# A change to a kernel

A Trainium2 kernel in raw Bass. Each change is traced through the code before it is run; then its result is given, and at the end why.

## The inputs

From the reference program:

~~~python
kernel_name = 'mk_conv_preact_d4_conv_nchw16_r4_758e38'
~~~

The reference program's inputs, by name, type and shape:

~~~text
x: float32 [8, 16, 128, 128]
L0_conv_weights: float32 [16, 16, 3, 3]
L0_conv_biases: float32 [16]
L2_conv_weight: float32 [16, 16, 3, 3]
L3_conv_K: float32 [3, 3, 16, 16]
~~~

## The kernel

This version passes the check below. Parts that the changes do not touch are left out, as marked.

~~~python
import concourse.bass as bass
import numpy as np
from concourse import mybir
from contextlib import ExitStack
B, C, H, W = 8, 16, 128, 128
G = 8
GC = C // G
EPS = 1e-5
TAPS = 3
WIN = 8
OUT_ROWS = WIN - TAPS + 1
NBLK = -(-H // OUT_ROWS)
LAST_ROW = H + 1 - WIN
OP = OUT_ROWS * C
FULL = (NBLK - 1) * OUT_ROWS
SPLIT_G = [(0, 4), (4, 4), (8, 4), (12, 4), (16, 4), (20, 2)]
NG = len(SPLIT_G)
WN = TAPS * OP
NMAT = 4
ROUNDS = C // (2 * NMAT)
NCHK = C // NMAT
STEPS = 5
K_IDENT = 0
K_SEL = K_IDENT + 128
K_RES = K_SEL + 128
K_TAP = K_RES + WN
K_HOT = K_TAP + TAPS * OUT_ROWS
K_EDGE = K_HOT + G
K_SHARE = K_EDGE + 4
K_ALL = K_SHARE + 4
def window_row(k):
    return OUT_ROWS * k - 1 if k < NBLK - 1 else LAST_ROW
# ... lines 33 to 35 left out
    row, ch = q // C, q % C
# ... lines 37 to 61 left out
def at(per, b, n=0):
    return b * per + n
def wait(eng, sem, value):
    if isinstance(value, int) and value <= 0:
        return
    eng.wait_ge(sem, value)
def build(nc, x, w0, b0, w2, w3, consts, y, rows_dram):
    f32, f32r = mybir.dt.float32, mybir.dt.float32r
    ALU, ACT, AX = mybir.AluOpType, mybir.ActivationFunctionType, mybir.AxisListType
    ctx = ExitStack()
    with ctx:
        def sb(name, shape, dt=f32):
            return ctx.enter_context(nc.sbuf_tensor(name, shape, dt))
        def pb(name, shape):
            return ctx.enter_context(nc.psum_tensor(name, shape, f32))
        def sem(name):
            return ctx.enter_context(nc.semaphore(name))
# ... lines 79 to 123 left out
            def __init__(self, name, own, host):
                self.name, self.base = name, own.base
                self.win, self.d, self.out, self.w, self.scaled = host.win, host.d, host.out, host.w, host.scaled
                self.col = sb(f"col_{name}", [128, 16])
                self.mv = sb(f"mv_{name}", [128, 2, 2])
                self.bn = sb(f"bn_{name}", [128, NBLK // 3 + 1, 6])
                self.s_stat, self.s_sum, self.s_ve, self.s_sd = own.s_stat, own.s_sum, own.s_ve, own.s_sd
                self.s_fix, self.s_w, self.s_dh, self.s_dl = own.s_fix, own.s_w, own.s_dh, own.s_dl
                self.s_acc, self.s_out, self.s_chain = own.s_acc, own.s_out, own.s_chain
# ... lines 133 to 139 left out
        DN = sb("DN", [H, C, W])
# ... lines 141 to 144 left out
        pick = sb("pick", [128, 2, G])
        E, X, XX, S, T0 = ([sb(f"{n}{s}", [128, NMAT, 128]) for s in range(2)]
                           for n in ("E", "X", "XX", "S", "T"))
        V = [sb(f"V{ch}", [128, NMAT, 128]) for ch in range(NCHK)]
        U = [sb(f"U{ch}", [128, NMAT, 128]) for ch in range(NCHK)]
# ... lines 150 to 154 left out
        conv_ps = [pb(f"conv_ps{i}", [128, 4, W]) for i in range(2)]
        R_ps = [pb(f"R_ps{s}", [128, NMAT, 128]) for s in range(2)]
        V_ps = [pb(f"V_ps{s}", [128, NMAT, 128]) for s in range(2)]
        win_ps = pb("win_ps", [128, 512])
# ... lines 159 to 179 left out
        s_Vp = sem("V_product")
        s_R = sem("powers_copied")
        s_TW = sem("T_copied")
        s_V = sem("V_ready")
        s_pair = sem("x_plus_xx_ready")
        s_S = sem("S_ready")
        s_Y = sem("Y_ready")
# ... lines 187 to 199 left out
        SP_X, POOL_X = (0, 1, 2, 5), (3, 4)
        SP_ROWS, POOL_ROWS = (0, 2, 3, 5), (1, 4)
        SP_Y, POOL_Y = (0, 2, 4, 5), (1, 3)
        def windows_of(groups):
            return sum(SPLIT_G[g][1] for g in groups)
# ... lines 205 to 210 left out
        def x1_moved(b):
            return at(16 * n_x1, b, -16 * n_x1_pool * (1 if isinstance(b, int) and b == 1 else 2))
        def load_x(eng, b, g):
            second = isinstance(b, int) and b == 1
            win = (cA1 if second else cA).win
            by_sp, by_pool = (s_xsp1, s_xpool1) if second else (s_xsp, cA.s_win)
            if second:
                eng.wait_ge(s_zero, 2)
            else:
                wait(eng, cA.s_dl, at(NG, b - 1, g + 1))
            k0, kn = SPLIT_G[g]
            for k in range(k0, k0 + kn):
                h0 = window_row(k)
                lo, hi = max(h0, 0), min(h0 + WIN, H)
                eng.dma_start(win[(lo - h0) * C:(hi - h0) * C, k, :],
                              x[bass.ds(b, 1), :, lo:hi, :].rearrange("b c h w -> (b h) c w"))\
                    .then_inc(by_sp if g in SP_X else by_pool, 16)
# ... lines 228 to 241 left out
        def store_x2(sp, b, ch):
            if ch == 0:
                wait(sp, cC.s_win, at(16 * n_x2, b))
            sp.wait_ge(s_x2, at(NCHK, b, ch + 1))
            cs = slice(NMAT * ch, NMAT * (ch + 1))
            sp.dma_start(rows_dram[1:H + 1, cs, :], x2[:, cs, :]).then_inc(s_xs, 16)
        def store_x2_edges(sp, b):
            sp.wait_ge(s_x2, at(NCHK, b, NCHK))
            sp.dma_start(rows_dram[0:1, :, :], x2[H - 1:H, :, :]).then_inc(s_xs, 16)
            sp.dma_start(rows_dram[H + 1:H + 2, :, :], x2[0:1, :, :]).then_inc(s_xs, 16)
# ... lines 252 to 259 left out
            def windows(first_row, n):
                return bass.AP(tensor=rows_dram.tensor, offset=rows_dram.offset + first_row * C * W,
                               ap=[[W, WIN * C], [OUT_ROWS * C * W, n], [1, W]])
# ... lines 263 to 265 left out
        def windows_from_windows(sp, b):
            sp.wait_ge(cC.s_out, at(NG, b, NG))
            wait(sp, cD.s_dl, at(NG, b))
            o, w, last = cC.out, cD.win, NBLK - 1
            above = window_row(last) - OUT_ROWS * (last - 1)
            below = OUT_ROWS * last - (LAST_ROW + 1)
            sp.dma_start(w[C:C + OP, :, :], o[:, :, :]).then_inc(cD.s_win, 16)
            sp.dma_start(w[0:C, 1:last, :], o[OP - C:OP, 0:last - 1, :]).then_inc(cD.s_win, 16)
            sp.dma_start(w[0:C, last, :], o[above * C:(above + 1) * C, last - 1, :]).then_inc(cD.s_win, 16)
            sp.dma_start(w[(WIN - 1) * C:, 0:last - 1, :], o[0:C, 1:last, :]).then_inc(cD.s_win, 16)
            sp.dma_start(w[(WIN - 1) * C:, last - 1, :], o[below * C:(below + 1) * C, last, :])\
                .then_inc(cD.s_win, 16)
        TAIL = [(k0, k1, min(k1 // SPLIT_G[0][1] + 1, NG)) for k0, k1 in ((0, 9), (9, 18), (18, NBLK))]
# ... lines 279 to 296 left out
            def rows(lo, hi):
                return y[bass.ds(b, 1), :, lo:hi, :].rearrange("b c h w -> (b h) c w")
# ... lines 299 to 310 left out
        def newton(dve, link, inv, ve, sd, t1, t2):
            link(dve.reciprocal(t1, sd))
            link(dve.tensor_tensor(t2, t1, t1, ALU.mult))
            link(dve.tensor_tensor(t2, t2, ve, ALU.mult))
            link(dve.tensor_scalar(t2, t2, -0.5, 1.5, ALU.mult, ALU.add))
            link(dve.tensor_tensor(inv, t1, t2, ALU.mult))
        class Chain:
            def __init__(self, eng, s, per, b, done=0):
                self.eng, self.s, self.per, self.b, self.n = eng, s, per, b, done
            def __call__(self, ins):
                self.n += 1
                ins.then_inc(self.s, 1)
                self.eng.wait_ge(self.s, at(self.per, self.b, self.n))
        MEAN, NEG, VE, SD, T1, T2, INV, OUTB, DEV, ADD, SPARE, PART, SUM = 0, 1, 2, 3, 4, 5, 6, 7, 8, 10, 12, 13, 14
        def col(c, j, n=1, rows=128):
            return c.col[0:rows, j:j + n]
        NWIN_1, NWIN_2, NWIN_3 = 3, 8, 5
        NWIN = NWIN_1 + NWIN_2 + NWIN_3 + 2
        def is_tail(c, b):
            return c is cD and isinstance(b, int) and b == B - 1
        def shares(dve, link, c, b, main, last):
            rows, j = (OP, 2) if is_tail(c, b) else (128, 0)
            link(dve.tensor_tensor(col(c, PART, rows=rows), last, share[0:rows, j + 1:j + 2], ALU.mult))
            dve.scalar_tensor_tensor(col(c, SUM, rows=rows), main, share[0:rows, j:j + 1],
                                     col(c, PART, rows=rows), ALU.mult, ALU.add).then_inc(c.s_stat, 1)
        def win_stats_1(dve, c, b, *parts):
            n, last = (n_x3 if c is cD else n_x), NBLK // 3
            tail = is_tail(c, b)
            rows, src = (OP, cC.out) if tail else (128, c.win)
            for part in parts:
                turn = b if c is cD or (isinstance(b, int) and b == 0) else b - 1
                if c is cA1 and part < 2:
                    dve.wait_ge(*((s_xsp1, 16 * n_xs_sp), (s_xpool1, 16 * n))[part])
                elif c is cA and part == 0:
                    dve.wait_ge(s_xsp, at(16 * n_xs_sp, turn, 16 * n_xs_sp))
                elif not tail and c is not cA1 and part == (1 if c is cA else 0):
                    dve.wait_ge(c.s_win, at(16 * n, turn, 16 * n))
                for j in (range(3), range(3, 6), range(6, last))[part]:
                    if tail:
                        dve.wait_ge(cC.s_out, at(NG, b, (3 * j + 2) // SPLIT_G[0][1] + 1))
                    dve.bn_stats(c.bn[0:rows, j, :], src[:, 3 * j:3 * j + 3, :])
                if part == 2:
                    link = Chain(dve, c.s_chain, NWIN, b)
                    link(dve.bn_stats(c.bn[0:rows, last, :], src[:, NBLK - 1, :]))
                    dve.memset(col(c, SPARE), 0.0)
                    dve.bn_aggr(c.mv[0:rows, 0, :], c.bn[0:rows, 0:last, :])
                    link(dve.bn_aggr(c.mv[0:rows, 1, :], c.bn[0:rows, last, :]))
                    shares(dve, link, c, b, c.mv[0:rows, 0, 0:1], c.mv[0:rows, 1, 0:1])
                    assert link.n == NWIN_1
        def win_stats_2(dve, c, b):
# ... lines 361 to 366 left out
            link(dve.tensor_tensor(dev2, dev2, dev2, ALU.mult))
            link(dve.tensor_tensor(dev2, dev2, c.mv[0:rows, :, 1], ALU.add))
            shares(dve, link, c, b, col(c, DEV, rows=rows), col(c, DEV + 1, rows=rows))
            link(dve.tensor_scalar(col(c, ADD, 2), edge_drop, col(c, MEAN), None, ALU.mult))
# ... lines 371 to 373 left out
            first = dve.tensor_scalar(c.win[:, 0, :], c.win[:, 0, :], edge_keep[:, 0:1], col(c, ADD),
                                      ALU.mult, ALU.add)
            if is_tail(c, b):
                first.then_inc(s_first, 1)
            if c is not cD:
                link(dve.tensor_tensor(col(c, OUTB, rows=OP), col(c, MEAN, rows=OP), bias[:, :], ALU.add))
            else:
                link(dve.tensor_copy(col(c, OUTB), col(c, MEAN)))
# ... lines 382 to 387 left out
        def last_window(dve, c):
            return dve.tensor_scalar(c.win[:, NBLK - 1, :], c.win[:, NBLK - 1, :], edge_keep[:, 1:2],
                                     col(c, ADD + 1), ALU.mult, ALU.add)
        def win_ve(dve, c, b):
            dve.wait_ge(c.s_sum, at(2, b, 2))
            dve.tensor_scalar(col(c, VE), win_ps[:, 1:2], EPS, None, ALU.add).then_inc(c.s_ve, 1)
        def win_stats_3(dve, c, b, ve=True):
            link = Chain(dve, c.s_chain, NWIN, b, NWIN_1 + NWIN_2)
            if ve:
                win_ve(dve, c, b)
            dve.wait_ge(c.s_sd, at(1, b, 1))
            newton(dve, link, col(c, INV), col(c, VE), col(c, SD), col(c, T1), col(c, T2))
        def win_weights(dve, c, b):
            conv_weights(dve, Chain(dve, c.s_chain, NWIN, b, NWIN - 2), c, b, col(c, INV))
        def conv_weights(dve, link, c, b, inv):
            if c is not cA1:
                wait(dve, c.s_acc, at(NG, b))
            if c is cC and isinstance(b, int) and b == 0:
                dve.wait_ge(cA.s_acc, 2 * NG)
            link(dve.scalar_tensor_tensor(c.scaled[:, :], c.base[:, :], inv, residual, ALU.mult, ALU.add))
            link(dve.tensor_copy(c.w[:, 0, :], c.scaled[:, :]))
            dve.tensor_tensor(c.w[:, 1, :], c.scaled[:, :], c.w[:, 0, :].bitcast(f32), ALU.subtract)\
                .then_inc(c.s_w, 1)
        def low_parts(dve, c, b, g):
            k0, kn = SPLIT_G[g]
            dve.wait_ge(c.s_dh, at(NG, b, g + 1))
            dve.scalar_tensor_tensor(c.d[:, 1, k0:k0 + kn, 1:W + 1], c.win[:, k0:k0 + kn, :], col(c, MEAN),
                                     c.d[:, 0, k0:k0 + kn, 1:W + 1].bitcast(f32),
                                     ALU.subtract, ALU.subtract).then_inc(c.s_dl, 1)
# ... lines 417 to 441 left out
        def win_mean(pe, c, b):
            rows = OP if is_tail(c, b) else 128
            pe.wait_ge(c.s_stat, at(2, b, 1))
            pe.matmul(win_ps[:, 0:1], same_group[0:rows, :], col(c, SUM, rows=rows), start=True, stop=True)\
                .then_inc(c.s_sum, 1)
        def win_var(pe, c, b):
            rows = OP if is_tail(c, b) else 128
            pe.wait_ge(c.s_stat, at(2, b, 2))
            pe.matmul(win_ps[:, 1:2], same_group[0:rows, :], col(c, SUM, rows=rows), start=True, stop=True)\
                .then_inc(c.s_sum, 1)
        NROW = 4 + 5
        def row_stats_1(dve, rows, s_bn, half):
            st = stB if s_bn is sB_bn else stC
            for g in range(half * G // 2, (half + 1) * G // 2):
                ins = dve.bn_stats(st[:, g, :], rows[:, GC * g:GC * (g + 1), :])
            if half == 1:
                ins.then_inc(s_bn, 1)
        def row_stats_2(dve, link, s_bn, s_sum, t, b):
# ... lines 460 to 463 left out
            dve.wait_ge(s_sum, at(2, b, 1))
            link(dve.tensor_reduce(mean, ps[:, 0:2 * G].rearrange("p (g a) -> p g a", a=2), AX.X, ALU.add))
            d, sq = dev[:, 0, :], dev[:, 1, :]
            link(dve.tensor_tensor(d.rearrange("p (g a) -> p g a", a=2),
                                   halves[:, :, 1].rearrange("p (g a) -> p g a", a=2),
                                   mean.unsqueeze(2).broadcast_to([128, G, 2]), ALU.subtract))
            link(dve.scalar_tensor_tensor(sq, d, float(GC * W // 2), d, ALU.mult, ALU.mult))
            dve.tensor_tensor(sq, sq, halves[:, :, 2], ALU.add).then_inc(s_bn, 1)
        def row_stats_3(dve, link, s_sum, s_ve, t, b):
            dve.wait_ge(s_sum, at(2, b, 2))
            ps = row_ps if s_sum is sB_sum else win_ps[:, 128:256]
            link(dve.tensor_reduce(t[:, 4, :], ps[:, 2 * G:4 * G].rearrange("p (g a) -> p g a", a=2),
                                   AX.X, ALU.add))
            dve.tensor_scalar(t[:, 2, :], t[:, 4, :], EPS, None, ALU.add).then_inc(s_ve, 1)
        def row_stats_4(dve, link, s_sd, t, b):
            dve.wait_ge(s_sd, at(1, b, 1))
            newton(dve, link, t[:, 1, :], t[:, 2, :], t[:, 3, :], t[:, 4, :], t[:, 5, :])
        def row_tiles(s_bn):
            return (stB, devB, row_ps) if s_bn is sB_bn else (stC, devC, win_ps[:, 128:256])
        def row_mean(pe, s_bn, s_sum, b):
            st, dev, ps = row_tiles(s_bn)
            pe.wait_ge(s_bn, at(2, b, 1))
            pe.matmul(ps[:, 0:2 * G], ones_mean[:, :],
                      st[:, :, :].rearrange("p g (a t) -> p (g a) t", t=3)[:, :, 1],
                      start=True, stop=True).then_inc(s_sum, 1)
        def row_var(pe, s_bn, s_sum, b):
            st, dev, ps = row_tiles(s_bn)
            pe.wait_ge(s_bn, at(2, b, 2))
            pe.matmul(ps[:, 2 * G:4 * G], ones_var[:, :], dev[:, 1, :], start=True, stop=True)\
                .then_inc(s_sum, 1)
# ... lines 494 to 529 left out
            act.activation(c.out[:, k0:k0 + kn, 0:wn], conv_ps[g % 2][0:OP, 0:kn, 0:wn], ACT.Identity,
                           bias=col(c, OUTB, rows=OP)).then_inc(c.s_out, 1)
        def copy_column(pool, out, in_):
            p, *n = out.shape
            ones = ones_all[0:p, 0:int(np.prod(n))]
            if len(n) == 3:
                ones = ones.rearrange("p (a k o) -> p a k o", a=n[0], o=1)
            else:
                ones = ones.unsqueeze(2)
            return pool.tensor_tensor(out, in_, ones, ALU.mult)
        def y_column(pool, i):
            pool.wait_ge(cC.s_out, at(NG, i, NG))
            wait(pool, s_y, at(16 * n_y, i))
            copy_column(pool, cD.out[:, :, W - 1:W], cC.out[:, :, W - 1:W]).then_inc(s_ycol, 1)
        per_P = 4 * NCHK
        T_ps = [V_ps[0], V_ps[1], conv_ps[0], conv_ps[1]]
        P_X, P_XX, P_UU, P_P = 0, 1, 2, 3
        V_V, V_U, V_T, V_Z = 0, 1, 2, 3
        C_X, C_XX, C_U, C_UU = 0, 1, 2, 3
        def nth(r, k, s):
            return 8 * r + 2 * k + s + 1
        def sp_cycle(sp, i, prev, nxt, nxt2):
            if prev:
                windows_from_windows(sp, i - 1)
            if prev and nxt2:
                for g in SP_X:
                    load_x(sp, i + 2, g)
            store_x2(sp, i, 0)
            store_x2(sp, i, 1)
            if nxt:
                for g in range(NG):
                    if prev or g not in POOL_ROWS:
                        rows_from_windows(sp, i + 1, g)
            store_x2(sp, i, 2)
            store_x2(sp, i, 3)
            store_x2_edges(sp, i)
            for g in range(NG):
                load_x2(sp, i, g)
            if prev:
                store_y(sp, i - 1)
        def pe_gram(pe, b, ch):
            s = ch % 2
            if ch >= 2:
                pe.wait_ge(s_W, at(NCHK, b, s + 1))
            for m in range(NMAT):
                ins = pe.matmul(R_ps[s][:, m, :], DN[:, NMAT * ch + m, :], DN[:, NMAT * ch + m, :],
                                start=True, stop=True)
            ins.then_inc(s_Gr, 1)
        def pe_norms(pe, b, prev, nxt):
            wait(pe, s_x2, at(NCHK, b))
            for ch in range(NCHK):
                if ch == NCHK - 1:
                    pe_gram(pe, b, 0)
                pe.wait_ge(s_DN, at(NCHK, b, ch + 1))
                if ch >= 2:
                    if isinstance(b, int) and b < 2:
                        pe.wait_ge(cA.s_out, at(NG, 1, NG + ch - 3))
                    else:
                        pe.wait_ge(cD.s_out, at(NG, b - 2, NG + ch - 3))
                for m in range(NMAT):
                    ins = pe.transpose(T_ps[ch][:, m, :], DN[:, NMAT * ch + m, :], ident)
                ins.then_inc(s_T, 1)
            pe_gram(pe, b, 1)
            for g in range(NG):
                if nxt and prev and g == 1:
                    win_mean(pe, cA, b + 1)
                if prev:
                    conv_group(pe, cC, b - 1, g, None, True)
                if g == 2:
                    pe.wait_ge(s_abs, at(1, b, 1))
                    pe.transpose(row_ps[0:2 * C, 128:256], sums[:, :, :].rearrange("p a c -> p (a c)"), ident)\
                        .then_inc(s_nT, 1)
                if g == 3:
                    pe.wait_ge(s_dg, at(1, b, 1))
                    pe.matmul(row_ps[:, 256:256 + 2 * C], ones_all[0:2 * C, :], diag[:, :],
                              start=True, stop=True).then_inc(s_nB, 1)
        def mm4(pe, out, left, right):
            for m in range(NMAT):
                ins = pe.matmul(out[:, m, :], left[:, m, :], right[:, m, :], start=True, stop=True)
            return ins
        def pe_V(pe, b, r, s):
            ch = 2 * r + s
            pe.wait_ge(s_V0s, at(NCHK, b, ch + 1))
            if r == 0:
                pe.wait_ge(s_V0, at(NCHK, b, ch + 1))
            else:
                pe.wait_ge(s_x2, at(NCHK, b, ch - 1))
            mm4(pe, V_ps[s], E[s], U[ch]).then_inc(s_Vp, 1)
        def pe_T(pe, b, r, s):
            ch = 2 * r + s
            pe.wait_ge(s_S, at(NCHK, b, ch + 1))
            mm4(pe, V_ps[s], S[s], V[ch]).then_inc(s_Vp, 1)
        def pe_P(pe, b, r, s):
            ch = 2 * r + s
            pe.wait_ge(s_R, at(per_P, b, nth(r, C_UU, s)))
            pe.wait_ge(s_Y, at(NCHK, b, ch + 1))
            mm4(pe, R_ps[s], X[s], XX[s]).then_inc(s_Rp, 1)
        def pe_Z(pe, b, r, s):
            ch = 2 * r + s
            pe.wait_ge(s_W, at(NCHK, b, ch + 1))
            pe.wait_ge(s_TW, at(NCHK, b, ch + 1))
            mm4(pe, V_ps[s], XX[s], T0[s]).then_inc(s_Vp, 1)
        def pe_round(pe, b, r, beside=None):
            for s in range(2):
                pe.wait_ge(s_R0, at(NCHK, b, 2 * r + s + 1))
                mm4(pe, R_ps[s], E[s], E[s]).then_inc(s_Rp, 1)
            pe_V(pe, b, r, 0)
            pe_V(pe, b, r, 1)
            for s in range(2):
                pe.wait_ge(s_R, at(per_P, b, nth(r, C_X, s)))
                mm4(pe, R_ps[s], X[s], X[s]).then_inc(s_Rp, 1)
            for s in range(2):
                pe.wait_ge(s_R, at(per_P, b, nth(r, C_XX, s)))
                pe.wait_ge(s_V, at(NCHK, b, 2 * r + s + 1))
                mm4(pe, V_ps[s], X[s], XX[s]).then_inc(s_Vp, 1)
            for s in range(2):
                pe.wait_ge(s_R, at(per_P, b, nth(r, C_U, s)))
                mm4(pe, R_ps[s], E[s], E[s]).then_inc(s_Rp, 1)
            pe_T(pe, b, r, 0)
            pe_P(pe, b, r, 0)
            pe_P(pe, b, r, 1)
            pe_T(pe, b, r, 1)
            if beside:
                beside()
            pe_Z(pe, b, r, 0)
            if r + 1 < ROUNDS:
                pe_gram(pe, b, 2)
            pe_Z(pe, b, r, 1)
            if r + 1 < ROUNDS:
                pe_gram(pe, b, 3)
        def pe_cycle(pe, i, prev, nxt, nxt2):
            pe_norms(pe, i, prev, nxt)
            if nxt and prev:
                win_var(pe, cA, i + 1)
            pe_round(pe, i, 0)
            for g in range(NG):
                if prev and nxt:
                    conv_group(pe, cA, i + 1, g, (cC, i - 1))
                if prev and nxt and g == 2:
                    win_mean(pe, cD, i - 1)
                if prev and nxt and g == 4:
                    win_var(pe, cD, i - 1)
            def last_window_stats():
                win_mean(pe, cD, i - 1)
                win_var(pe, cD, i - 1)
            pe_round(pe, i, 1, None if nxt else last_window_stats)
            for g in range(NG):
                if nxt and (g == 2 if prev else g == 0):
                    row_mean(pe, sB_bn, sB_sum, i + 1)
                if prev:
                    conv_group(pe, cD, i - 1, g, (cA, i + 1) if nxt else (cC, i - 1))
                if g == 2:
                    row_mean(pe, sC_bn, sC_sum, i)
                if nxt and g == 3:
                    row_var(pe, sB_bn, sB_sum, i + 1)
                if g == 3:
                    row_var(pe, sC_bn, sC_sum, i)
        def pe_end(pe):
            i = B - 1
            for g in range(NG):
                conv_group(pe, cC, i, g, (cD, i - 1))
            win_mean(pe, cD, i)
            win_var(pe, cD, i)
            for g in range(NG):
                conv_group(pe, cD, i, g, (cC, i))
        def act_sqrt(act, s_ve, s_sd, out, in_, b):
            act.wait_ge(s_ve, at(1, b, 1))
            act.activation(out, in_, ACT.Sqrt).then_inc(s_sd, 1)
        def act_norms(act, b, prev, nxt):
            for ch in range(NCHK):
                act.wait_ge(s_T, at(NCHK, b, ch + 1))
                act.activation(V[ch][:, :, :], T_ps[ch][:, :, :], ACT.Copy).then_inc(s_V0, 1)
            for g in range(NG):
                if prev and g < 2:
                    high_parts(act, cC, b - 1, 2 + 2 * g)
                    high_parts(act, cC, b - 1, 3 + 2 * g)
                if prev:
                    conv_out(act, cC, b - 1, g)
                if nxt and prev and g >= 3:
                    high_parts(act, cA, b + 1, g - 3)
        def act_power(act, b, r, k, s):
            ch = 2 * r + s
            if k == C_U:
                act.wait_ge(s_Vp, at(per_P, b, nth(r, V_U, s)))
                act.activation(E[s][:, :, :], V_ps[s][:, :, :], ACT.Copy).then_inc(s_R, 1)
            else:
                act.wait_ge(s_Rp, at(per_P, b, nth(r, (P_X, P_XX, None, P_UU)[k], s)))
                if k == C_UU:
                    act.wait_ge(s_pair, at(NCHK, b, ch + 1))
                act.activation((X, XX, None, X)[k][s][:, :, :], R_ps[s][:, :, :], ACT.Copy).then_inc(s_R, 1)
        def act_T(act, b, r, s):
            act.wait_ge(s_Vp, at(per_P, b, nth(r, V_T, s)))
            act.activation(T0[s][:, :, :], V_ps[s][:, :, :], ACT.Copy).then_inc(s_TW, 1)
        def win_sqrt(act, c, b):
            act_sqrt(act, c.s_ve, c.s_sd, col(c, SD), col(c, VE), b)
        def keep_x1(act, b):
            wait(act, s_xs, at(16 * n_xs, b))
            c1 = NMAT * NCHK // 2
            act.activation(x2[:, c1:C, :], x1[:, c1:C, :], ACT.Copy).then_inc(s_keep, 1)
        def act_cycle(act, i, prev, nxt, nxt2):
            act_norms(act, i, prev, nxt)
            for k in range(4):
                act_power(act, i, 0, k, 0)
                act_power(act, i, 0, k, 1)
                if nxt and prev and k == 0:
                    win_sqrt(act, cA, i + 1)
                    high_parts(act, cA, i + 1, 3)
            keep_x1(act, i)
            act_T(act, i, 0, 0)
            if nxt and prev:
                high_parts(act, cA, i + 1, 4)
            act_T(act, i, 0, 1)
            if nxt and prev:
                high_parts(act, cA, i + 1, 5)
            for g in range(NG):
                if nxt and prev:
                    conv_out(act, cA, i + 1, g)
                if nxt and prev and g == 4:
                    win_sqrt(act, cD, i - 1)
            for k in range(4):
                act_power(act, i, 1, k, 0)
                act_power(act, i, 1, k, 1)
                if prev and nxt and k == 0:
                    high_parts(act, cD, i - 1, 0)
            if prev and nxt:
                high_parts(act, cD, i - 1, 1)
            act_T(act, i, 1, 0)
            if prev and nxt:
                high_parts(act, cD, i - 1, 2)
            act_T(act, i, 1, 1)
            if prev and not nxt:
                win_sqrt(act, cD, i - 1)
            for g in range(NG):
                if prev and (g > 2 or not nxt):
                    high_parts(act, cD, i - 1, g)
            for g in range(NG):
                if prev:
                    conv_out(act, cD, i - 1, g)
                if nxt and g == 3:
                    act_sqrt(act, sB_ve, sB_sd, tB[:, 3, :], tB[:, 2, :], i + 1)
                if g == 3:
                    act_sqrt(act, sC_ve, sC_sd, tC[:, 3, :], tC[:, 2, :], i)
            high_parts(act, cC, i, 0)
            high_parts(act, cC, i, 1)
        def act_end(act):
            i = B - 1
            for g in range(2, NG):
                high_parts(act, cC, i, g)
            for g in range(NG):
                conv_out(act, cC, i, g)
            win_sqrt(act, cD, i)
            for g in range(NG):
                high_parts(act, cD, i, g)
            for g in range(NG):
                conv_out(act, cD, i, g)
        NROW_B = NROW + 1
        perB = NROW_B + 4
        perRC = NROW + 7
        def dve_norms(dve, b, prev, nxt):
            link = Chain(dve, s_chainB, perB, b, NROW_B)
            for ch in range(NCHK):
                dve.wait_ge(s_DN, at(NCHK, b, ch + 1))
                dve.tensor_reduce(sums[:, 0, NMAT * ch:NMAT * (ch + 1)], DN[:, NMAT * ch:NMAT * (ch + 1), :],
                                  AX.X, ALU.add, apply_absolute_value=True)
            if prev:
                low_parts(dve, cC, b - 1, 2)
                low_parts(dve, cC, b - 1, 3)
            for ch in range(NCHK):
                dve.wait_ge(s_V0, at(NCHK, b, ch + 1))
                ins = dve.tensor_reduce(sums[:, 1, NMAT * ch:NMAT * (ch + 1)], V[ch][:, :, :],
                                        AX.X, ALU.add, apply_absolute_value=True)
            ins.then_inc(s_abs, 1)
            if prev:
                low_parts(dve, cC, b - 1, 4)
                low_parts(dve, cC, b - 1, 5)
            dve.wait_ge(s_nT, at(1, b, 1))
            link(dve.tensor_reduce(top[:, :], row_ps[0:2 * C, 128:256], AX.X, ALU.max))
            dve.tensor_scalar(diag[:, :], ident[0:2 * C, 0:2 * C], top[:, :], None, ALU.mult)\
                .then_inc(s_dg, 1)
            if nxt and prev:
                win_stats_2(dve, cA, b + 1)
            dve.wait_ge(s_nB, at(1, b, 1))
            link(dve.tensor_copy(norms[:, :], row_ps[:, 256:256 + C]))
            link(dve.scalar_tensor_tensor(scl[:, 0, :], norms[:, :], -1.0, row_ps[:, 256 + C:256 + 2 * C],
                                          ALU.mult, ALU.mult))
            link(dve.reciprocal(scl[:, 1, :], scl[:, 0, :]))
            dve_R0(dve, b, 0)
            dve.scalar_tensor_tensor(scl[:, 2, :].rearrange("p (g a) -> p g a", a=GC),
                                     scl[:, 1, :].rearrange("p (g a) -> p g a", a=GC), -1.0,
                                     tB[:, 4, :].unsqueeze(2).broadcast_to([128, G, GC]),
                                     ALU.mult, ALU.mult).then_inc(s_sc, 1)
            dve_R0(dve, b, 1)
        def dve_R0(dve, b, ch):
            s = ch % 2
            dve.wait_ge(s_Gr, at(NCHK, b, ch + 1))
            for m in range(NMAT):
                ins = dve.scalar_tensor_tensor(E[s][:, m, :], R_ps[s][:, m, :],
                                               scl[:, 1, NMAT * ch + m:NMAT * ch + m + 1], ident,
                                               ALU.mult, ALU.add)
            ins.then_inc(s_R0, 1)
        def dve_step(dve, b, r, k, s):
            ch = 2 * r + s
            if k == 0:
                dve.wait_ge(s_Vp, at(per_P, b, nth(r, V_V, s)))
                dve.tensor_tensor(V[ch][:, :, :], V_ps[s][:, :, :], U[ch][:, :, :], ALU.add).then_inc(s_V, 1)
            elif k == 1:
                dve.wait_ge(s_pair, at(NCHK, b, ch + 1))
                dve.wait_ge(s_R, at(per_P, b, nth(r, C_U, s)))
                dve.tensor_tensor(S[s][:, :, :], V_ps[s][:, :, :], S[s][:, :, :], ALU.add).then_inc(s_S, 1)
            elif k == 2:
                dve.wait_ge(s_R, at(per_P, b, nth(r, C_UU, s)))
                dve.tensor_tensor(XX[s][:, :, :], R_ps[s][:, :, :], E[s][:, :, :], ALU.add).then_inc(s_Y, 1)
            elif k == 3:
                dve.wait_ge(s_Rp, at(per_P, b, nth(r, P_P, s)))
                dve.tensor_tensor(XX[s][:, :, :], R_ps[s][:, :, :], XX[s][:, :, :], ALU.add).then_inc(s_W, 1)
            else:
                dve.wait_ge(s_Vp, at(per_P, b, nth(r, V_Z, s)))
                dve.wait_ge(s_UT, at(NCHK, b, ch + 1))
                if ch == 0:
                    wait(dve, s_xs, at(16 * n_xs, b))
                dve.tensor_tensor(x2[:, NMAT * ch:NMAT * (ch + 1), :], V_ps[s][:, :, :],
                                  U[ch][:, :, :], ALU.add).then_inc(s_x2, 1)
        def dve_rows_C_mean(dve, link, b):
            row_stats_2(dve, link, sC_bn, sC_sum, tC, b)
            link(dve.tensor_tensor(pick[:, 0, :], tC[:, 0, :], onehot, ALU.mult))
            link(dve.tensor_reduce(col(cC, MEAN), pick[:, 0, :], AX.X, ALU.add))
            dve.tensor_scalar(col(cC, NEG), col(cC, MEAN), -1.0, None, ALU.mult).then_inc(cC.s_fix, 1)
            link(dve.tensor_copy(col(cC, OUTB), col(cC, MEAN)))
        def dve_rows_C_weights(dve, link, b):
            row_stats_4(dve, link, sC_sd, tC, b)
            link(dve.tensor_tensor(pick[:, 1, :], tC[:, 1, :], onehot, ALU.mult))
            link(dve.tensor_reduce(col(cC, INV), pick[:, 1, :], AX.X, ALU.add))
            conv_weights(dve, link, cC, b, col(cC, INV))
            assert link.n == perRC, link.n
        def dve_rows_B_end(dve, link, b):
            row_stats_4(dve, link, sB_sd, tB, b)
            link(dve.tensor_tensor(tB[:, 4, :], tB[:, 2, :], tB[:, 1, :], ALU.mult))
            assert link.n == NROW_B, link.n
        def stationary(dve, c, dy):
            base = c.base[:, :].rearrange("p (x r c) -> p x r c", x=TAPS, r=OUT_ROWS)
            tmp = c.scaled[:, :].rearrange("p (x r c) -> p x r c", x=TAPS, r=OUT_ROWS)
            n = (cA, cC, cD).index(c) * (2 * TAPS - 1) + (2 * dy if dy else 1)
            dve.tensor_tensor(
                tmp if dy else base,
                c.compact[:, dy, :, :].unsqueeze(2).broadcast_to([128, TAPS, OUT_ROWS, C]),
                tap_mask[:, dy, :].unsqueeze(1).unsqueeze(3).broadcast_to([128, TAPS, OUT_ROWS, C]),
                ALU.mult).then_inc(s_toep, 1)
            dve.wait_ge(s_toep, n)
            if dy:
                dve.tensor_tensor(base, base, tmp, ALU.add).then_inc(s_toep, 1)
                dve.wait_ge(s_toep, n + 1)
        def dve_cycle(dve, i, prev, nxt, nxt2):
            dve_norms(dve, i, prev, nxt)
            if nxt and prev:
                win_ve(dve, cA, i + 1)
                low_parts(dve, cA, i + 1, 0)
                low_parts(dve, cA, i + 1, 1)
                win_stats_3(dve, cA, i + 1, False)
            for k in range(STEPS):
                for s in range(2):
                    dve_step(dve, i, 0, k, s)
                    if not prev and 1 <= k < 1 + TAPS:
                        step = 2 * (k - 1) + s
                        stationary(dve, (cC, cD)[step // TAPS], step % TAPS)
                    if nxt and prev:
                        if (k, s) == (0, 1):
                            win_weights(dve, cA, i + 1)
                        if (k, s) in ((2, 1), (3, 1)):
                            low_parts(dve, cA, i + 1, k)
                        if k == 4:
                            low_parts(dve, cA, i + 1, 4 + s)
            if prev:
                win_stats_1(dve, cD, i - 1, 0)
            if prev and nxt:
                win_stats_1(dve, cD, i - 1, 1, 2)
            dve_R0(dve, i, 2)
            dve_R0(dve, i, 3)
            if prev and nxt:
                win_stats_2(dve, cD, i - 1)
            if nxt2:
                win_stats_1(dve, cA, i + 2, 0)
            if prev and nxt:
                win_stats_3(dve, cD, i - 1)
                win_weights(dve, cD, i - 1)
            if not nxt:
                win_stats_1(dve, cD, i - 1, 1, 2)
            if nxt2:
                win_stats_1(dve, cA, i + 2, 1)
            for k in range(STEPS):
                for s in range(2):
                    dve_step(dve, i, 1, k, s)
                    if nxt2 and (k, s) == (0, 1):
                        win_stats_1(dve, cA, i + 2, 2)
                    if not prev and (k, s) == (3, 1):
                        dve.wait_ge(s_x1, x1_moved(i + 2))
                        dve.wait_ge(s_x1_pool, 2 * 16 * n_x1_pool)
                        row_stats_1(dve, x1, sB_bn, 0)
                    if not prev and (k, s) == (4, 0):
                        row_stats_1(dve, x1, sB_bn, 1)
                    if prev and nxt and (k, s) == (1, 1):
                        dve.wait_ge(s_x1, x1_moved(i + 2))
                        row_stats_1(dve, x1, sB_bn, 0)
                    if prev and nxt and (k, s) == (2, 1):
                        low_parts(dve, cD, i - 1, 0)
                    if prev and nxt and (k, s) == (3, 1):
                        low_parts(dve, cD, i - 1, 1)
                    if prev and nxt and (k, s) == (4, 0):
                        row_stats_1(dve, x1, sB_bn, 1)
                    if not nxt and (k, s) == (3, 1):
                        win_stats_2(dve, cD, i - 1)
                    if not nxt and (k, s) == (4, 0):
                        win_stats_3(dve, cD, i - 1)
            if prev and not nxt:
                win_weights(dve, cD, i - 1)
                low_parts(dve, cD, i - 1, 0)
                low_parts(dve, cD, i - 1, 1)
            dve.wait_ge(s_x2, at(NCHK, i, NCHK))
            row_stats_1(dve, x2, sC_bn, 0)
            if prev:
                low_parts(dve, cD, i - 1, 2)
            row_stats_1(dve, x2, sC_bn, 1)
            if nxt:
                link_B = Chain(dve, s_chainB, perB, i + 1)
                row_stats_2(dve, link_B, sB_bn, sB_sum, tB, i + 1)
            if prev:
                low_parts(dve, cD, i - 1, 3)
                low_parts(dve, cD, i - 1, 4)
            link = Chain(dve, s_chainC, perRC, i)
            dve_rows_C_mean(dve, link, i)
            if nxt:
                row_stats_3(dve, link_B, sB_sum, sB_ve, tB, i + 1)
            if prev:
                low_parts(dve, cD, i - 1, 5)
            row_stats_3(dve, link, sC_sum, sC_ve, tC, i)
            if nxt:
                dve_rows_B_end(dve, link_B, i + 1)
            dve_rows_C_weights(dve, link, i)
            low_parts(dve, cC, i, 0)
            low_parts(dve, cC, i, 1)
        def dve_end(dve):
            for g in range(2, NG):
                low_parts(dve, cC, B - 1, g)
            win_stats_1(dve, cD, B - 1, 0, 1, 2)
            win_stats_2(dve, cD, B - 1)
            win_stats_3(dve, cD, B - 1)
            win_weights(dve, cD, B - 1)
            for g in range(NG):
                if g == 4:
                    dve.wait_ge(s_tail[2], 16 * n_tail[2])
                    last_window(dve, cD).then_inc(s_last, 1)
                if g == 5:
                    dve.wait_ge(s_last, 1)
                low_parts(dve, cD, B - 1, g)
        def pool_DN(pool, b):
            pool.wait_ge(sB_bn, at(2, b, 2))
            wait(pool, s_Gr, at(NCHK, b))
            for ch in range(NCHK):
                gs = slice(ch * NMAT // GC, (ch + 1) * NMAT // GC)
                pool.tensor_tensor(
                    DN[:, NMAT * ch:NMAT * (ch + 1), :].rearrange("p (g a) w -> p g (a w)", a=GC),
                    x1[:, NMAT * ch:NMAT * (ch + 1), :].rearrange("p (g a) w -> p g (a w)", a=GC),
                    tB[:, 0, gs].unsqueeze(2).broadcast_to([128, NMAT // GC, GC * W]),
                    ALU.subtract).then_inc(s_DN, 1)
        def pool_pads(pool, b, *groups):
            for g in groups:
                k0, kn = SPLIT_G[g]
                pool.wait_ge(cC.s_dl, at(NG, b, g + 1))
                d = cC.d[:, :, k0:k0 + kn, :]
                copy_column(pool, d[:, :, :, 0:1], d[:, :, :, W:W + 1].bitcast(f32))
                copy_column(pool, d[:, :, :, W + 1:W + 2], d[:, :, :, 1:2].bitcast(f32)).then_inc(s_pad, 1)
        def pool_add(pool, b, ch):
            pool.wait_ge(s_V, at(NCHK, b, ch + 1))
            if ch == 2:
                pool.wait_ge(s_keep, at(1, b, 1))
            kept = x1 if ch < 2 else x2
            pool.tensor_tensor(U[ch][:, :, :], V[ch][:, :, :], kept[:, NMAT * ch:NMAT * (ch + 1), :],
                               ALU.add).then_inc(s_U, 1)
        def pool_T(pool, b, ch):
            pool.wait_ge(s_TW, at(NCHK, b, ch + 1))
            pool.wait_ge(s_U, at(NCHK, b, ch + 1))
            pool.tensor_tensor(U[ch][:, :, :], U[ch][:, :, :], T0[ch % 2][:, :, :], ALU.add).then_inc(s_UT, 1)
        def pool_pair(pool, b, ch):
            r, s = ch // 2, ch % 2
            pool.wait_ge(s_R, at(per_P, b, nth(r, C_XX, s)))
            pool.tensor_tensor(S[s][:, :, :], X[s][:, :, :], XX[s][:, :, :], ALU.add).then_inc(s_pair, 1)
        def pool_cycle(pool, i, prev, nxt, nxt2):
            if prev:
                pool_pads(pool, i - 1, 2, 3, 4, 5)
            for ch in range(NCHK):
                pool.wait_ge(s_sc, at(1, i, 1))
                pool.tensor_tensor(U[ch][:, :, :], V[ch][:, :, :],
                                   scl[:, 2, NMAT * ch:NMAT * (ch + 1)].unsqueeze(2)
                                   .broadcast_to([128, NMAT, 128]), ALU.mult).then_inc(s_V0s, 1)
            pool_pair(pool, i, 0)
            pool_pair(pool, i, 1)
            if prev:
                y_column(pool, i - 1)
            pool_add(pool, i, 0)
            pool_add(pool, i, 1)
            pool_T(pool, i, 0)
            pool_T(pool, i, 1)
            if not prev:
                for g in POOL_ROWS:
                    rows_from_windows(pool, i + 1, g, s_x1_pool, POOL_ROWS[0])
            elif nxt2:
                for g in POOL_X:
                    load_x(pool, i + 2, g)
            pool_pair(pool, i, 2)
            pool_pair(pool, i, 3)
            pool_add(pool, i, 2)
            pool_add(pool, i, 3)
            pool_T(pool, i, 2)
            pool_T(pool, i, 3)
            if nxt:
                pool_DN(pool, i + 1)
            pool_pads(pool, i, 0, 1)
        def cycles(eng, cycle):
            cycle(eng, 0, False, True, True)
            cycle(eng, 1, True, True, True)
            with eng.Fori(2, B - 2) as i:
                cycle(eng, i, True, True, True)
            cycle(eng, B - 2, True, True, False)
            cycle(eng, B - 1, True, False, False)
        def load_taps(sp, c):
            sp.dma_start(c.compact[:, :, :, :].rearrange("p y x c -> p (y x c)"),
                         bass.AP(tensor=c.weights.tensor, offset=c.weights.offset,
                                 ap=[[0, WIN], [TAPS * TAPS * C, C], [1, TAPS * TAPS * C]]))\
                .then_inc(s_wld if c is cA else s_wrest, 16)
        @block.sync
        def _(sp):
            sp.dma_start(cst[:, :], consts).then_inc(s_cst, 16)
            load_taps(sp, cA)
            sp.wait_ge(s_zero, 1)
            for g in SP_X:
                load_x(sp, 0, g)
            load_taps(sp, cC)
            load_taps(sp, cD)
            sp.dma_start(bias[:, :], bass.AP(tensor=b0.tensor, offset=b0.offset,
                                             ap=[[0, OUT_ROWS], [1, C], [1, 1]])).then_inc(s_wrest, 16)
            for g in SP_X:
                load_x(sp, 1, g)
            for g in SP_ROWS:
                rows_from_windows(sp, 0, g)
            for g in SP_X:
                load_x(sp, 2, g)
            cycles(sp, sp_cycle)
            windows_from_windows_last(sp)
            store_y(sp, B - 1, SP_Y)
            sp.wait_ge(s_y, 16 * (n_y * B - windows_of(POOL_Y)))
            sp.wait_ge(s_yrow, 16 * B)
        @block.gpsimd
        def _(pool):
            pool.wait_ge(s_zero, 1)
            for g in POOL_X:
                load_x(pool, 0, g)
            pool.memset(ones_mean[:, :], 1.0 / (GC * W)).then_inc(s_init, 1)
            pool.memset(ones_var[:, :], 1.0 / (GC * H * W)).then_inc(s_init, 1)
            pool.memset(ones_all[:, :], 1.0).then_inc(s_init, 1)
            for c in (cA, cA1):
                pool.memset(c.d[:, :, :, 0:1].bitcast(f32), 0.0).then_inc(s_init, 1)
                pool.memset(c.d[:, :, :, W + 1:W + 2].bitcast(f32), 0.0).then_inc(s_init, 1)
            for g in POOL_X:
                load_x(pool, 1, g)
            for g in POOL_ROWS:
                rows_from_windows(pool, 0, g, s_x1_pool)
            pool_DN(pool, 0)
            for g in POOL_X:
                load_x(pool, 2, g)
            cycles(pool, pool_cycle)
            pool_pads(pool, B - 1, 2, 3, 4, 5)
            y_column(pool, B - 1)
            store_y(pool, B - 1, POOL_Y, s_y_pool)
            pool.wait_ge(s_y_pool, 16 * windows_of(POOL_Y))
        @block.scalar
        def _(act):
            win_sqrt(act, cA, 0)
            for g in range(NG):
                high_parts(act, cA, 0, g)
            for g in range(NG):
                conv_out(act, cA, 0, g)
                if g == 3:
                    win_sqrt(act, cA1, 1)
                    high_parts(act, cA1, 1, 0)
                    high_parts(act, cA1, 1, 1)
                if g == 4:
                    high_parts(act, cA1, 1, 2)
            for g in range(3, NG):
                high_parts(act, cA1, 1, g)
            for g in range(NG):
                conv_out(act, cA1, 1, g)
                if g == 5:
                    act_sqrt(act, sB_ve, sB_sd, tB[:, 3, :], tB[:, 2, :], 0)
            cycles(act, act_cycle)
            act_end(act)
        def first_convs(dve):
            win_stats_1(dve, cA, 0, 0, 1, 2)
            dve.wait_ge(s_wrest, 16 * 3)
            win_stats_2(dve, cA, 0)
            win_stats_3(dve, cA, 0)
            win_weights(dve, cA, 0)
            for g in range(NG):
                low_parts(dve, cA, 0, g)
            win_stats_1(dve, cA1, 1, 0, 1, 2)
            win_stats_2(dve, cA1, 1)
            win_stats_3(dve, cA1, 1)
            win_weights(dve, cA1, 1)
            for g in range(NG):
                low_parts(dve, cA1, 1, g)
        @block.vector
        def _(dve):
            for c in (cA, cA1, cD):
                dve.memset(c.win[:, 0, :], 0.0)
                dve.memset(c.win[:, NBLK - 1, :], 0.0).then_inc(s_zero, 1)
            dve.wait_ge(s_cst, 16)
            dve.wait_ge(s_wld, 16)
            for dy in range(TAPS):
                stationary(dve, cA, dy)
            first_convs(dve)
            dve.wait_ge(s_x1, x1_moved(1))
            dve.wait_ge(s_x1_pool, 16 * n_x1_pool)
            row_stats_1(dve, x1, sB_bn, 0)
            row_stats_1(dve, x1, sB_bn, 1)
            link = Chain(dve, s_chainB, perB, 0)
            row_stats_2(dve, link, sB_bn, sB_sum, tB, 0)
            row_stats_3(dve, link, sB_sum, sB_ve, tB, 0)
            dve_rows_B_end(dve, link, 0)
# ... lines 1156 to 1176 left out
def kernel(x, L0_conv_weights, L0_conv_biases, L2_conv_weight, L3_conv_K):
    import concourse.bacc as bacc
    from concourse.bass_utils import run_bass_kernel_spmd
    def taps(w):
        return np.ascontiguousarray(w)
# ... lines 1182 to 1190 left out
    args = [nc.dram_tensor(n, a.shape, mybir.dt.from_np(a.dtype), kind="ExternalInput").ap()
            for n, a in arrays.items()]
    y = nc.dram_tensor("y", (B, C, H, W), mybir.dt.float32, kind="ExternalOutput").ap()
    rows_dram = nc.dram_tensor("rows_dram", (H + 2, C, W), mybir.dt.float32, kind="Internal").ap()
# ... lines 1195 to 1198 left out
~~~

## The check

Each version is built for the chip and then run in the instruction-level simulator with its race detector on. The run must end, and the outputs must be finite and agree with the reference within bounds. A version can fail by a data race, a semaphore race, a deadlock, NaN or inf, wrong values, a read of memory that it has not written, or a refusal by the build. The simulator fills memory that was never written with NaN and refuses most reads of bytes that still belong to an earlier tile.

## Change 1, to the kernel above

~~~diff
--- before.py
+++ after.py
@@ -644,6 +644,7 @@
                 mm4(pe, V_ps[s], X[s], XX[s]).then_inc(s_Vp, 1)
             for s in range(2):
                 pe.wait_ge(s_R, at(per_P, b, nth(r, C_U, s)))
+                pe.wait_ge(s_pair, at(NCHK, b, 2 * r + s + 1))
                 mm4(pe, R_ps[s], E[s], E[s]).then_inc(s_Rp, 1)
             pe_T(pe, b, r, 0)
             pe_P(pe, b, r, 0)
@@ -714,8 +715,6 @@
                 act.activation(E[s][:, :, :], V_ps[s][:, :, :], ACT.Copy).then_inc(s_R, 1)
             else:
                 act.wait_ge(s_Rp, at(per_P, b, nth(r, (P_X, P_XX, None, P_UU)[k], s)))
-                if k == C_UU:
-                    act.wait_ge(s_pair, at(NCHK, b, ch + 1))
                 act.activation((X, XX, None, X)[k][s][:, :, :], R_ps[s][:, :, :], ACT.Copy).then_inc(s_R, 1)
         def act_T(act, b, r, s):
             act.wait_ge(s_Vp, at(per_P, b, nth(r, V_T, s)))
@@ -896,6 +895,9 @@
                             win_weights(dve, cA, i + 1)
                         if (k, s) in ((2, 1), (3, 1)):
                             low_parts(dve, cA, i + 1, k)
+                    if (k, s) == (0, 1):
+                        dve_pair(dve, i, 0)
+                        dve_pair(dve, i, 1)
                         if k == 4:
                             low_parts(dve, cA, i + 1, 4 + s)
             if prev:
@@ -920,6 +922,9 @@
                     dve_step(dve, i, 1, k, s)
                     if nxt2 and (k, s) == (0, 1):
                         win_stats_1(dve, cA, i + 2, 2)
+                    if (k, s) == (0, 1):
+                        dve_pair(dve, i, 2)
+                        dve_pair(dve, i, 3)
                     if not prev and (k, s) == (3, 1):
                         dve.wait_ge(s_x1, x1_moved(i + 2))
                         dve.wait_ge(s_x1_pool, 2 * 16 * n_x1_pool)
@@ -1008,10 +1013,10 @@
             pool.wait_ge(s_TW, at(NCHK, b, ch + 1))
             pool.wait_ge(s_U, at(NCHK, b, ch + 1))
             pool.tensor_tensor(U[ch][:, :, :], U[ch][:, :, :], T0[ch % 2][:, :, :], ALU.add).then_inc(s_UT, 1)
-        def pool_pair(pool, b, ch):
+        def dve_pair(dve, b, ch):
             r, s = ch // 2, ch % 2
-            pool.wait_ge(s_R, at(per_P, b, nth(r, C_XX, s)))
-            pool.tensor_tensor(S[s][:, :, :], X[s][:, :, :], XX[s][:, :, :], ALU.add).then_inc(s_pair, 1)
+            dve.wait_ge(s_R, at(per_P, b, nth(r, C_XX, s)))
+            dve.tensor_tensor(S[s][:, :, :], R_ps[s][:, :, :], X[s][:, :, :], ALU.add).then_inc(s_pair, 1)
         def pool_cycle(pool, i, prev, nxt, nxt2):
             if prev:
                 pool_pads(pool, i - 1, 2, 3, 4, 5)
@@ -1020,8 +1025,6 @@
                 pool.tensor_tensor(U[ch][:, :, :], V[ch][:, :, :],
                                    scl[:, 2, NMAT * ch:NMAT * (ch + 1)].unsqueeze(2)
                                    .broadcast_to([128, NMAT, 128]), ALU.mult).then_inc(s_V0s, 1)
-            pool_pair(pool, i, 0)
-            pool_pair(pool, i, 1)
             if prev:
                 y_column(pool, i - 1)
             pool_add(pool, i, 0)
@@ -1034,8 +1037,6 @@
             elif nxt2:
                 for g in POOL_X:
                     load_x(pool, i + 2, g)
-            pool_pair(pool, i, 2)
-            pool_pair(pool, i, 3)
             pool_add(pool, i, 2)
             pool_add(pool, i, 3)
             pool_T(pool, i, 2)
~~~

### Trace

1. The diff, hunk by hunk.
 - `pe_round`: a wait on `s_pair` at `at(NCHK, b, 2*r+s+1)` before the `E[s]` × `E[s]` product into `R_ps[s]`.
 - `act_power`: the `C_UU` wait on `s_pair` goes.
 - `dve_cycle`, round 0: `dve_pair(dve, i, 0)` and `dve_pair(dve, i, 1)` go in under a new `if (k, s) == (0, 1):`, ahead of the existing `if k == 4:` lines.
 - `dve_cycle`, round 1: the same for chunks 2 and 3, after `win_stats_1(dve, cA, i + 2, 2)`.
 - `pool_pair` becomes `dve_pair`: VectorE writes `S[s]` from `R_ps[s]` and `X[s]`.
 - `pool_cycle`: four `pool_pair` calls go, in two hunks.

2. The PE wait. In cycle 0, round 0, s = 0, PE waits `s_pair >= 1`, and for s = 1 it waits `s_pair >= 2`. The increments come only from `dve_pair`, on one engine, in chunk order 0, 1, 2, 3. At b = 1 the values are 5 to 8. For b = B-1 = 7 the last is 32. Counts and thresholds agree. The wait keeps the next write of `R_ps[s]` behind the new VectorE read of that bank.

3. The removed ACT wait guarded `X[s]`: C_UU writes UU over `X[s]`, which the pair reads. Can ACT now overwrite it early? ACT waits `s_Rp` for `P_UU`. PE issues that matmul only after `s_pair`, so the increment on the matmul's completion follows the pair. That order covers the removed wait.

4. The operands of `dve_pair`. `R_ps[s]` is PSUM and `X[s]` is SBUF, so there is one tensor input from PSUM, within the limit that the Trainium skill's PSUM page gives for VectorE. The output is fp32 in SBUF. Shapes are all [128, 4, 128].
 Does `R_ps[s]` hold the X·X product then? `dve.wait_ge(s_R, at(per_P, b, nth(r, C_XX, s)))` follows ACT's copy of that product, so ACT has finished reading the bank, and PE is held by step 2. `X[s]` was written by the earlier C_X copy, whose increment is on the same ACT queue. The sum equals the old X + XX.

5. `S[s]` reuse. The former contents are read by `pe_T` of the previous round. The new write waits for `s_R` C_XX of this round, which needs a PE matmul issued after that `pe_T`; the Trainium skill's TensorE page has matmuls start and complete in program order. VectorE's next read of `S[s]`, in `dve_step` k = 1, waits `s_pair` at ch + 1 on VectorE itself, so the same-engine read after write has its semaphore.

6. Does the placement block anything? At (0, 1) VectorE waits for C_XX of s = 0 and 1. PE reaches X·X after `pe_V` and the C_X copies; the `E`, `U` inputs of `pe_V` come from PE's and Pool's earlier work. PE's next item, `X`·`XX` into `V_ps`, waits `s_V`, which steps (0, 0) and (0, 1) have already given. ACT's `win_sqrt(act, cA, i + 1)` sits between C_X and C_XX, and its `s_ve` comes from `win_ve`, before the loop on VectorE. No cycle arises here.

7. Indentation of the round 0 hunk. The code after the change reads:
 `if (k, s) == (0, 1):`
 `    dve_pair(dve, i, 0)`
 `    dve_pair(dve, i, 1)`
 `    if k == 4:`
 `        low_parts(dve, cA, i + 1, 4 + s)`
 Before, `if k == 4:` was under `if nxt and prev:`. Now it belongs to the new condition, where k is 0. Is the call ever reached? For k = 0, s = 1 the inner test is false; for k = 4 the outer test is false. So `low_parts(dve, cA, i + 1, 4)` and `(…, 5)` run in no cycle. No printed line elsewhere runs them for b >= 2: `first_convs` covers only b = 0 and b = 1.

8. Count `cA.s_dl`. `first_convs` gives 6 for b = 0 and 6 for b = 1, if `cA1` shares `cA`'s semaphore (its construction is left out; without sharing the count would only be lower). That makes 12 before the cycles. The waits for x of image 2 reach `at(6, 1, 6)` = 12 and are met. Cycle 0 has `prev` false and adds nothing. In cycle 1, image 2 gets groups 0 and 1 before the round, then 2 and 3 at (2, 1) and (3, 1): total 16. The old code reached 18.

9. Who needs 17 or 18? In `pool_cycle(1)`, `elif nxt2:` runs `load_x(pool, 3, g)` for g = 3, 4. Its line `wait(eng, cA.s_dl, at(NG, b - 1, g + 1))` asks 12 + 4 = 16, then 12 + 5 = 17. Pool stops at 17. In `sp_cycle(1)`, `load_x(sp, 3, 5)` asks 18, so SP stops as well. Its `store_x2` lines come after.

10. Can VectorE supply the 17th increment later? The next `cA` increment is `low_parts(dve, cA, 3, 0)` in cycle 2. VectorE must first end cycle 1, including `dve_step(dve, 1, 1, 4, 0)`, which waits `s_UT >= at(4, 1, 3)` = 7. Pool posts that increment in `pool_T(pool, 1, 2)`, which comes after the blocked `load_x` on Pool's queue. So VectorE cannot pass, and Pool waits on VectorE. VectorE may stop sooner, at `win_stats_1(dve, cA, 3, 1)`, whose `c.s_win` count includes Pool's loads for image 3. Either place closes the cycle using printed lines alone; `conv_group` is partly left out and is not needed.

11. Round 1 hunk: the pair for chunks 2 and 3 stands alone under its own condition, and the following `if not prev and (k, s) == (3, 1):` keeps its level. Nothing is swallowed there. The name `dve_pair` is defined after `dve_cycle` but before `@block.vector`, so it exists when called.

12. Removed Pool calls: `y_column` and `pool_add` keep their own waits (`cC.s_out`, `s_V`). `pool_add` waits on `s_V`, not on the pair, so nothing on Pool loses an order it relied on.

13. Weighing. The move of the pair sum itself is ordered on every buffer checked. The swallowed `if k == 4:` removes two `cA.s_dl` increments per cycle from cycle 1 on, and Pool, SP and VectorE then wait on each other on every schedule. Missing low parts would also spoil values, but no output of that kind is reached first. The forecast is a deadlock in cycle 1.

Verdict before the run: it deadlocks (chance of passing: 2 in 100).

### Result

The version deadlocked.

~~~text
DeadlockException: Deadlock detected!
simulate(): machine quiescent with 22 timeline(s) still parked — deadlock:
  core 0 I-1396: parked on SemWait { wait: SyncWait { sync_type: semaphore, id: 115, ant_name: Some("acc_A_ready"), wait_mode: sem_ge_imm, wait_value: Some(17), wait_reg: None }, receive_overhead_ns: 8 }
  core 0 I-188: parked on SemWait { wait: SyncWait { sync_type: semaphore, id: 114, ant_name: Some("dl_A_ready"), wait_mode: sem_ge_imm, wait_value: Some(18), wait_reg: None }, receive_overhead_ns: 0 }
  core 0 I-2563: parked on SemWait { wait: SyncWait { sync_type: semaphore, id: 143, ant_name: Some("x_loaded_by_sp"), wait_mode: sem_ge_imm, wait_value: Some(672), wait_reg: None }, receive_overhead_ns: 7 }
[cut]
~~~

## Trying a fix

Steps 7 to 9 found it: `dl_A_ready` stops at 16, short of SP's 18 for `load_x(sp, 3, 5)`. `x_loaded_by_sp` 672 is 3 × 224, image 3's part 0 in `win_stats_1`; `acc_A_ready` 17 likely waits on group 4. The output is cut.

~~~diff
--- before.py
+++ after.py
@@ -896,9 +896,9 @@
                         if (k, s) in ((2, 1), (3, 1)):
                             low_parts(dve, cA, i + 1, k)
+                        if k == 4:
+                            low_parts(dve, cA, i + 1, 4 + s)
                     if (k, s) == (0, 1):
                         dve_pair(dve, i, 0)
                         dve_pair(dve, i, 1)
-                        if k == 4:
-                            low_parts(dve, cA, i + 1, 4 + s)
             if prev:
                 win_stats_1(dve, cD, i - 1, 0)
~~~

`low_parts` for groups 4 and 5 runs again under `nxt and prev`, so `cA.s_dl` reaches 18 in cycle 1. The pairs stay on VectorE in every cycle, after `win_weights` at (0, 1). The remaining risk is a race hidden by the deadlock, such as `T0` reuse once ordered through Pool's pair. `dve_step` k = 4 waits `s_UT` before the next round's pair, which covers it. Left-out lines keep some doubt. Chance of passing: 91 in 100.

The patched version passed the check.

The run confirms that the reordered lines end the deadlock with all four pair sums still on VectorE; it does not single out the `T0` order, and the patched version was not run on a chip. It cures the fault and gives up no part of the change. The forecast's "in every cycle, after `win_weights` at (0, 1)" is false: cycles 0 and B - 1 skip `win_weights`. The `acc_A_ready` reading guessed at left-out lines.

## Why change 1 failed

The rule is in the code: a wait whose increment no reachable instruction posts never ends. The two missing counts, 17 and 18, close a ring: Pool needs 17 and SP needs 18. SP cannot load the last windows of image 3 and VectorE, which would post the later increments, waits for those windows.

In the passing kernel the nesting of `if k == 4:` under `if nxt and prev:` protected the lines. A chip would hang as well, since the semaphores stand in the program itself (not run).

The trace in hindsight. Steps 7 to 9 decided it. Step 10's "VectorE may stop sooner, at `win_stats_1(dve, cA, 3, 1)`" is false: part 0 comes first and waits on `s_xsp`, which SP's missing load keeps short. Step 6's "`E`, `U` inputs of `pe_V` come from PE's and Pool's earlier work" is false for `E`, which VectorE's `dve_R0` writes. Step 13's "two `cA.s_dl` increments per cycle from cycle 1 on" is false for the last cycle, where `nxt` is false and none is lost. Step 8 assumed that `cA1` shares `cA`'s semaphore, its construction being left out; the passing kernel bears that out, since SP's `load_x(sp, 2, 5)` asks `cA.s_dl` for 12 before SP's cycles begin. The patched version's pass agrees with steps 2 to 5 in the simulator.

To carry over. When a block is inserted between the branches of an indented loop body, reread which condition each following line now belongs to, then recount the increments of any semaphore whose posting call moved under a new condition.
